# A change to a kernel

A Trainium2 kernel in raw Bass. Each change is traced through the code before it is run; then its result is given, and at the end why.

## The inputs

From the reference program:

~~~python
kernel_name = 'mk_seq_postln_d1_jaxref_r4_10acc4'
_drawn_inputs = setup_inputs
def setup_inputs(seed: int=0):
    np.random.seed(seed)
    _w = jnp.asarray
    def _L0_attn_setup():
        import jax, jax.numpy as jnp
        import numpy as np
        D_MODEL = 256
        D_STATE = 16
        D_CONV = 4
        EXPAND = 2
        D_INNER = EXPAND * D_MODEL
        DT_RANK = D_MODEL // 16
        BATCH = 4
        SEQ = 512
        key = jax.random.key(seed)
        ks = jax.random.split(key, 9)
        s = lambda k, shape, sc: jax.random.normal(k, shape, jnp.float32) * sc
        x = s(ks[0], (BATCH, SEQ, D_MODEL), 1.0)
        W_in = s(ks[1], (2 * D_INNER, D_MODEL), D_MODEL ** (-0.5))
        conv_w = s(ks[2], (D_INNER, D_CONV), D_CONV ** (-0.5))
        conv_b = s(ks[3], (D_INNER,), 0.02)
        W_xproj = s(ks[4], (DT_RANK + 2 * D_STATE, D_INNER), D_INNER ** (-0.5))
        W_dt = s(ks[5], (D_INNER, DT_RANK), DT_RANK ** (-0.5))
        b_dt = jax.random.uniform(ks[6], (D_INNER,), jnp.float32, -4.0, -1.0)
        A_log = jnp.log(jnp.tile(jnp.arange(1, D_STATE + 1, dtype=jnp.float32), (D_INNER, 1)))
        D_skip = jnp.ones((D_INNER,), jnp.float32)
        W_out = s(ks[7], (D_MODEL, D_INNER), D_INNER ** (-0.5))
        return dict(x=x, W_in=W_in, conv_w=conv_w, conv_b=conv_b, W_xproj=W_xproj, W_dt=W_dt, b_dt=b_dt, A_log=A_log, D_skip=D_skip, W_out=W_out)
    _L0_attn_in = _L0_attn_setup()
    def _L0_ffn_setup():
        import jax, jax.numpy as jnp
        import numpy as np
        DIM = 256
        HIDDEN = 768
        SCALE = 1.0 / 127.0
        def _dequant(w_int, dtype):
            return w_int.astype(dtype) * jnp.asarray(SCALE, dtype)
        key = jax.random.key(seed)
        k_x, k_g, k_u, k_d = jax.random.split(key, 4)
        x = jax.random.normal(k_x, (4, 512, DIM), dtype=jnp.float32)
        w_gate = jax.random.randint(k_g, (HIDDEN, DIM), -127, 128, dtype=jnp.int32)
        w_up = jax.random.randint(k_u, (HIDDEN, DIM), -127, 128, dtype=jnp.int32)
        w_down = jax.random.randint(k_d, (DIM, HIDDEN), -127, 128, dtype=jnp.int32)
        return {'x': x, 'w_gate': w_gate, 'w_up': w_up, 'w_down': w_down}
    _L0_ffn_in = _L0_ffn_setup()
    _d = {'L0_attn_x': _L0_attn_in['x'], 'L0_attn_W_in': _L0_attn_in['W_in'], 'L0_attn_conv_w': _L0_attn_in['conv_w'], 'L0_attn_conv_b': _L0_attn_in['conv_b'], 'L0_attn_W_xproj': _L0_attn_in['W_xproj'], 'L0_attn_W_dt': _L0_attn_in['W_dt'], 'L0_attn_b_dt': _L0_attn_in['b_dt'], 'L0_attn_A_log': _L0_attn_in['A_log'], 'L0_attn_D_skip': _L0_attn_in['D_skip'], 'L0_attn_W_out': _L0_attn_in['W_out'], 'L0_ffn_w_gate': _L0_ffn_in['w_gate'], 'L0_ffn_w_up': _L0_ffn_in['w_up'], 'L0_ffn_w_down': _L0_ffn_in['w_down']}
    _x0 = _d['L0_attn_x']
    _d['L0_attn_x'] = jax.random.normal(jax.random.fold_in(jax.random.key(seed), 1), (8, 1024, 256), dtype=_x0.dtype)
    del _x0
    return _d
def setup_inputs(seed=0):
    import zlib
    import numpy as np
    out = dict(_drawn_inputs(seed))
    spreads = {'L0_attn_D_skip': (1.0, 0.2)}
    factors = {'L0_attn_conv_b': 4.852}
    for name, (base, spread) in spreads.items():
        noise = np.random.default_rng([zlib.crc32(name.encode()), seed]).standard_normal(out[name].shape)
        drawn = base * np.exp(spread * noise) if base else spread * noise
        out[name] = jnp.asarray(drawn.astype(out[name].dtype))
    for name, factor in factors.items():
        out[name] = (out[name] * factor).astype(out[name].dtype)
    return out
~~~

## The kernel

This version passes the check below.

~~~python
from contextlib import ExitStack
import concourse.bass as bass
from concourse import mybir
P = 128
T = 512
TB = T // P
TS = 32
DM = 256
DI = 512
CB = DI // P
N = 16
R = 16
KW = 4
HD = 768
HB = HD // P
DH = DM // P
EPS = 1e-5
QUADS = CB * N // 4
STEPS = CB * N
EXP_LN_SET = "natural_log_exp_and_others"
ALU = mybir.AluOpType
ACT = mybir.ActivationFunctionType
F32 = mybir.dt.float32
I32 = mybir.dt.int32
PE_SIDE = {
    (0, 0): [("xi", 0)], (0, 1): [("gT", 0)], (0, 2): [("xi", 1)], (0, 3): [("gT", 1)],
    (1, 0): [("xi", 2)], (1, 1): [("gT", 2)], (1, 2): [("xi", 3)], (1, 3): [("gT", 3)],
    (2, 0): [("z", 0)], (2, 1): [("out", 0)], (2, 3): [("z", 1)],
    (3, 0): [("out", 1)], (3, 1): [("z", 2)], (3, 3): [("z", 3)],
    (4, 0): [("out", 2)], (4, 2): [("out", 3)], (5, 1): [("xproj", 0)],
    (5, 3): [("x1T", 0)], (6, 0): [("dt", 0)], (6, 1): [("dt", 1), ("x1T", 1)],
    (6, 2): [("dt", 2)], (6, 3): [("dt", 3)],
    (7, 1): [("gate", 0)], (7, 3): [("up", 0)], (8, 1): [("gate", 1)], (8, 3): [("up", 1)],
    (9, 1): [("gate", 2)], (9, 3): [("up", 2)], (10, 1): [("gate", 3)], (10, 3): [("up", 3)],
    (11, 1): [("gate", 4)], (11, 3): [("up", 4)], (12, 1): [("gate", 5)], (12, 3): [("up", 5)],
    (13, 2): [("down", 0)], (14, 0): [("down", 1)], (14, 2): [("down", 2)], (15, 1): [("down", 3)],
}
ACT_SIDE = {
    (0, 1): [("xi", 0)], (0, 2): [("gT", 0)], (0, 3): [("xi", 1)],
    (1, 0): [("gT", 1)], (1, 1): [("xi", 2)], (1, 2): [("gT", 2)], (1, 3): [("xi", 3)],
    (2, 0): [("gT", 3)], (2, 1): [("z", 0)], (3, 0): [("z", 1)], (3, 2): [("z", 2)],
    (4, 0): [("z", 3)],
    (5, 2): [("xproj", 0)], (6, 0): [("x1T", 0)], (6, 2): [("x1T", 1)],
    (7, 2): [("tanh", 0)], (8, 2): [("tanh", 1)], (9, 2): [("tanh", 2)], (10, 2): [("tanh", 3)],
    (11, 2): [("tanh", 4)], (12, 2): [("tanh", 5)],
    (13, 0): [("log", 0)], (14, 2): [("log", 1)],
}
SILU_QUAD = 4
SILU_ORDER = [
    ("side", 0), ("decay", 0), ("hT", 0), ("decay", 1), ("hT", 1), ("side", 1), ("decay", 2), ("side", 2),
    ("decay", 3), ("side", 3),
    ("u", 0), ("u", 1), ("hT", 2), ("u", 2), ("u", 3), ("hT", 3), ("sz", 0), ("sz", 1), ("hT", 4),
    ("sz", 2), ("sz", 3), ("decay", 4), ("side", 4), ("decay", 5), ("hT", 5), ("side", 5),
    ("decay", 6), ("hT", 6), ("side", 6), ("decay", 7), ("hT", 7), ("side", 7),
]
DVE_SIDE = {
    (0, 0): [("dt_half", 1)], (0, 2): [("conv", 0, 0)], (0, 3): [("conv", 0, 1)],
    (1, 0): [("conv", 1, 0), ("gate_y", 3)],
    (1, 1): [("conv", 1, 1)],
    (1, 2): [("norm2", 0), ("conv", 2, 0)], (1, 3): [("conv", 2, 1)],
    (2, 0): [("conv", 3, 0)], (2, 1): [("conv", 3, 1)], (2, 3): [("r1", 0)],
    (3, 1): [("r1", 1)], (4, 1): [("r1", 2)], (4, 3): [("r1", 3)], (5, 0): [("norm1", 0)],
    (5, 1): [("gate_y", 0)], (6, 1): [("xb", 0)], (6, 2): [("xb", 1)],
    (6, 3): [("xb", 2)], (7, 0): [("xb", 3)], (7, 1): [("min", 0)],
    (7, 3): [("gs", 0)], (8, 1): [("hid", 0)], (8, 3): [("gs", 1)], (9, 1): [("gate_y", 1), ("hid", 1)],
    (9, 3): [("gs", 2)], (10, 1): [("hid", 2)], (10, 3): [("gs", 3)], (11, 1): [("hid", 3)],
    (11, 3): [("gs", 4)], (12, 1): [("hid", 4)], (12, 3): [("gs", 5)], (13, 1): [("hid", 5), ("gate_y", 2)],
    (13, 3): [("dt_half", 0), ("min", 1)],
    (14, 0): [("r2", 0)], (14, 2): [("r2", 1)], (15, 0): [("r2", 2)], (15, 2): [("r2", 3)],
}
class Chunk:
    def __init__(self, row, half):
        self.row, self.half = row, half
    def __add__(self, d):
        return Chunk(self.row, self.half + d)
    @property
    def parity(self):
        return self.half % 2
    def count(self, per, i):
        return self.row * (2 * per) + (self.half * per + i)
    def tokens(self):
        return self.row * (2 * T) + self.half * T
def wait(eng, sem, value):
    if not isinstance(value, int) or value > 0:
        eng.wait_ge(sem, value)
def decay_bank(parity, i):
    return (i + parity) % 3
def decay_before(parity, i):
    if i >= 3:
        return i - 3
    bank = decay_bank(parity, i)
    return max(j for j in range(STEPS) if decay_bank(1 - parity, j) == bank) - STEPS
def mamba_ffn(nc, x, xT, W_inT, conv_w, conv_b, W_xT, W_dtT, b_dt, A_log, D_skip, W_outT,
              w_gT, w_uT, w_dT, out):
    ROWS = x.shape[0] // (2 * T)
    bc_dram = nc.dram_tensor("bc_scratch", [2 * N, T], F32, kind="Internal").ap()
    with ExitStack() as ctx:
        def sb(name, shape, dt=F32):
            return ctx.enter_context(nc.sbuf_tensor(name, shape, dt))
        def pb(name):
            return ctx.enter_context(nc.psum_tensor(name, [P, 512], F32))
        def sem(name):
            return ctx.enter_context(nc.semaphore(name))
        w_in = sb("w_in", [P, DH, 2 * DI])
        w_x = sb("w_x", [P, CB, R + 2 * N])
        w_dt = sb("w_dt", [R, DI])
        w_out = sb("w_out", [P, CB, DM])
        w_g = sb("w_g", [P, DH, HD])
        w_u = sb("w_u", [P, DH, HD])
        w_d = sb("w_d", [P, HB, DM])
        cw = sb("cw", [P, CB, KW])
        cbias = sb("cbias", [P, CB])
        bdt = sb("bdt", [P, CB])
        dsk = sb("dsk", [P, CB])
        a_neg = sb("a_neg", [P, CB, N])
        ident = sb("ident", [P, P])
        diag_d = sb("diag_d", [P, CB, P])
        of_token = sb("of_token", [P, TS])
        half_neg = sb("half_neg", [P, TB])
        eps = sb("eps", [P, TB])
        spare = sb("spare", [P, 1])
        xt = sb("xt", [P, 2, DH, T])
        res = sb("res", [P, TB, DM])
        xi = sb("xi", [P, 2, KW - 1 + T])
        hist = sb("hist", [P, CB, KW - 1])
        acc = sb("acc", [P, CB, T])
        u = sb("u", [P, 2, CB, T])
        dt = sb("dt", [P, CB, T])
        dtu = sb("dtu", [P, CB, T])
        sz = sb("sz", [P, TB, DI])
        b_all = sb("b_all", [P, N, T])
        c_col = sb("c_col", [P, 4, N])
        diag_c = sb("diag_c", [P, 4, N, TS])
        dbl = sb("dbl", [R + 2 * N, T])
        drive = sb("drive", [P, 4, 2, T])
        h = sb("h", [P, 2, T, 4])
        state = sb("state", [P, STEPS])
        hT = sb("hT", [P, 4, T])
        yg = sb("yg", [P, TB, DI])
        hid = sb("hid", [P, HB, T])
        stats = sb("stats", [P, 2, TB, 6])
        mv = sb("mv", [P, 2, TB, 2])
        var = sb("var", [P, 2, TB])
        rstd = sb("rstd", [P, 2, TB])
        decay = [pb(f"decay{i}") for i in range(3)]
        tp = [pb(f"tp{i}") for i in range(2)]
        yb = pb("yb")
        bx = pb("bx")
        by = pb("by")
        l_w = sem("l_w"); l_xt = [sem("l_xt0"), sem("l_xt1")]; l_res = sem("l_res")
        st_bc = sem("st_bc"); l_c = sem("l_c"); l_b = [sem(f"l_b{g}") for g in range(4)]
        st_out = sem("st_out")
        p_t = sem("p_t"); p_y = sem("p_y"); p_xi = sem("p_xi"); p_z = sem("p_z"); p_x = sem("p_x")
        p_dt = sem("p_dt"); p_gT = sem("p_gT"); p_out = sem("p_out"); p_x1T = sem("p_x1T")
        p_gate = sem("p_gate"); p_up = sem("p_up"); p_down = sem("p_down")
        a_da = sem("a_da"); a_ev = sem("a_ev"); a_xi = sem("a_xi"); a_u = sem("a_u"); a_z = sem("a_z")
        a_sz = sem("a_sz"); a_dbl = sem("a_dbl"); a_e = sem("a_e"); a_ln = sem("a_ln")
        a_gT = sem("a_gT"); a_x1T = sem("a_x1T"); a_th = sem("a_th"); a_set = sem("a_set")
        v_h = sem("v_h"); v_st = sem("v_st"); v_yg = sem("v_yg"); v_conv = sem("v_conv")
        v_xb = sem("v_xb"); v_mn = sem("v_mn"); v_dt = sem("v_dt"); v_dtu = sem("v_dtu")
        v_r1 = sem("v_r1"); v_s1 = sem("v_s1"); v_x1 = sem("v_x1"); v_gs = sem("v_gs")
        v_hid = sem("v_hid"); v_r2 = sem("v_r2"); v_s2 = sem("v_s2"); v_o = sem("v_o")
        v_set = sem("v_set")
        g_set = sem("g_set"); g_dr = sem("g_dr"); g_dc = sem("g_dc")
        g_n = [sem("g_n1"), sem("g_n2")]
        loads = [
            (w_in[:, :, :], W_inT.rearrange("(a p) n -> p a n", p=P)),
            (w_x[:, :, :], W_xT.rearrange("(a p) n -> p a n", p=P)),
            (w_dt[:, :], W_dtT),
            (w_out[:, :, :], W_outT.rearrange("(a p) n -> p a n", p=P)),
            (w_g[:, :, :].bitcast(I32), w_gT.rearrange("(a p) n -> p a n", p=P)),
            (w_u[:, :, :].bitcast(I32), w_uT.rearrange("(a p) n -> p a n", p=P)),
            (w_d[:, :, :].bitcast(I32), w_dT.rearrange("(a p) n -> p a n", p=P)),
            (cw[:, :, :], conv_w.rearrange("(a p) n -> p a n", p=P)),
            (cbias[:, :], conv_b),
            (bdt[:, :], b_dt),
            (dsk[:, :], D_skip),
            (a_neg[:, :, :], A_log.rearrange("(a p) n -> p a n", p=P)),
        ]
        ALL_LOADED = 16 * len(loads)
        SETUP_V = 8
        block = ctx.enter_context(nc.Block())
        @block.sync
        def _(eng):
            def load_xt(k):
                eng.dma_start(xt[:, k.parity, :, :],
                              xT[:, bass.ds(k.tokens(), T)].rearrange("(a p) t -> p a t", p=P))\
                   .then_inc(l_xt[k.parity], 16)
            def spread_bc(k):
                wait(eng, a_dbl, k.count(1, 1))
                eng.dma_start(bc_dram, dbl[R:R + 2 * N, :]).then_inc(st_bc, 16)
                wait(eng, st_bc, k.count(16, 16))
                for n in range(N):
                    g, s = n // 4, n % 4
                    eng.dma_start(c_col[s:P - 3 + s:4, g, :], bc_dram[N + n, :].rearrange("(b t) -> t b", t=TS),
                                  allow_slow_non_contiguous=True).then_inc(l_c, 16)
            def load_b(g):
                src = bc_dram[4 * g:4 * g + 4, :].rearrange("(o n) t -> o n t", o=1)
                eng.dma_start(b_all[:, 4 * g:4 * g + 4, :], src.to_broadcast([P, 4, T]))\
                   .then_inc(l_b[g], 16)
            def store(k):
                wait(eng, v_o, k.count(4, 4))
                eng.dma_start(out[bass.ds(k.tokens(), T), :].rearrange("(a p) d -> p a d", p=P),
                              res[:, :, :]).then_inc(st_out, 16)
            def load_res(k):
                wait(eng, st_out, k.count(16, 0))
                eng.dma_start(res[:, :, :],
                              x[bass.ds(k.tokens(), T), :].rearrange("(a p) d -> p a d", p=P))\
                   .then_inc(l_res, 16)
            def chunk(k, tail, head, more, late=True):
                if late:
                    store(k + -2)
                if tail:
                    load_res(k + -1)
                if head:
                    spread_bc(k + 1)
                if more:
                    if tail:
                        wait(eng, p_up, k.count(6, 0))
                    else:
                        wait(eng, p_z, k.count(4, 4))
                    load_xt(k + 2)
                if head:
                    for g in range(4):
                        wait(eng, g_dr, k.count(32, 24 + 2 * g + 2))
                        load_b(g)
            for dst, src in loads:
                eng.dma_start(dst, src).then_inc(l_w, 16)
            load_xt(Chunk(0, 0))
            load_xt(Chunk(0, 1))
            spread_bc(Chunk(0, 0))
            for g in range(4):
                load_b(g)
            for half in range(2):
                chunk(Chunk(0, half), half == 1, True, True, False)
            with eng.Fori(1, ROWS - 1) as row:
                for half in range(2):
                    chunk(Chunk(row, half), True, True, True)
            for half in range(2):
                chunk(Chunk(ROWS - 1, half), True, half == 0, False)
            kl = Chunk(ROWS - 1, 1)
            store(kl + -1)
            load_res(kl)
            store(kl)
            eng.wait_ge(st_out, 2 * ROWS * 16)
        @block.gpsimd
        def _(eng):
            def drive_unit(k, j):
                cb, n = j // 8, 2 * (j % 8)
                wait(eng, v_h, k.count(STEPS, 2 * (j - 4) + 2))
                if cb == 0 and n % 4 == 0:
                    wait(eng, l_b[n // 4], k.count(16, 16))
                if j % 16 == 0:
                    wait(eng, v_dtu, k.count(2, j // 16 + 1))
                src = dtu[:, cb, :].rearrange("p (o t) -> p o t", o=1).to_broadcast([P, 2, T])
                nc.gpsimd.tensor_tensor(drive[:, j % 4, :, :], src, b_all[:, n:n + 2, :],
                                        ALU.mult).then_inc(g_dr, 1)
            def diagonals(k, g):
                if g == 0:
                    wait(eng, l_c, k.count(16 * N, 16 * N))
                wait(eng, p_y, k.count(64, -64 + 4 * (12 + g) + 4))
                mask = of_token[:, :].rearrange("p (o t) -> p o t", o=1).to_broadcast([P, N, TS])
                col = c_col[:, g, :].rearrange("p (b o) -> p b o", o=1).to_broadcast([P, N, TS])
                nc.gpsimd.tensor_tensor(diag_c[:, g, :, :], mask, col, ALU.mult).then_inc(g_dc, 1)
            def inverse_std(k, norm):
                wait(eng, (v_s1, v_s2)[norm], k.count(8, 8))
                nc.gpsimd.tensor_tensor(var[:, norm, :], mv[:, norm, :, 1], eps[:, :], ALU.add)\
                  .then_inc(g_n[norm], 1)
                eng.wait_ge(g_n[norm], k.count(2, 1))
                nc.gpsimd.tensor_tensor(rstd[:, norm, :], var[:, norm, :], half_neg[:, :], ALU.pow)\
                  .then_inc(g_n[norm], 1)
            def chunk(k, tail, head, late=True):
                for q in range(QUADS):
                    drive_unit(k, 2 * q)
                    drive_unit(k, 2 * q + 1)
                    if q == 1 and late:
                        inverse_std(k + -2, 1)
                    if q == 4 and tail:
                        inverse_std(k + -1, 0)
                    if q in (0, 1):
                        diagonals(k, q + 2)
                    if q in (14, 15) and head:
                        diagonals(k + 1, q - 14)
            nc.gpsimd.memset(ident[:, :], 0.0).then_inc(g_set, 1)
            nc.gpsimd.memset(half_neg[:, :], -0.5).then_inc(g_set, 1)
            nc.gpsimd.memset(eps[:, :], EPS).then_inc(g_set, 1)
            nc.gpsimd.memset(of_token[:, :], 1.0).then_inc(g_set, 1)
            eng.wait_ge(g_set, 4)
            nc.gpsimd.affine_select(out=ident[:, :], in_=ident[:, :], compare_op=ALU.not_equal, fill=1.0,
                                    base=0, pattern=[[-1, P]], channel_multiplier=1).then_inc(g_set, 1)
            eng.wait_ge(g_set, 5)
            for base, sign in ((0, 1), (3, -1)):
                nc.gpsimd.affine_select(out=of_token[:, :], in_=of_token[:, :], compare_op=ALU.is_ge,
                                        fill=0.0, base=base, pattern=[[-4 * sign, TS]],
                                        channel_multiplier=sign).then_inc(g_set, 1)
                eng.wait_ge(g_set, 6 if sign > 0 else 7)
            diagonals(Chunk(0, 0), 0)
            diagonals(Chunk(0, 0), 1)
            for half in range(2):
                chunk(Chunk(0, half), half == 1, True, False)
            with eng.Fori(1, ROWS - 1) as row:
                for half in range(2):
                    chunk(Chunk(row, half), True, True)
            for half in range(2):
                chunk(Chunk(ROWS - 1, half), True, half == 0)
            inverse_std(Chunk(ROWS - 1, 0), 1)
            inverse_std(Chunk(ROWS - 1, 1), 0)
            inverse_std(Chunk(ROWS - 1, 1), 1)
        @block.scalar
        def _(eng):
            act = nc.scalar.activation
            def decay_step(k, i):
                cb, n = i // N, i % N
                wait(eng, v_h, k.count(STEPS, decay_before(k.parity, i) + 1))
                if i % 32 == 0:
                    wait(eng, v_dt, k.count(2, i // 32 + 1))
                act(decay[decay_bank(k.parity, i)][:, :], dt[:, cb, :], ACT.Exp,
                    scale=a_neg[:, cb, n:n + 1]).then_inc(a_da, 1)
            def evacuate(k, g):
                wait(eng, p_t, k.count(64, g + 1))
                wait(eng, p_y, k.count(64, g - 3))
                act(hT[:, g % 4, :], tp[g % 2][:, :], ACT.Copy).then_inc(a_ev, 1)
            def copy_xi(k, cb):
                wait(eng, p_xi, k.count(4, cb + 1))
                if cb >= 2:
                    wait(eng, v_conv, k.count(24, 6 * (cb - 1)))
                else:
                    wait(eng, v_dt, k.count(2, 0))
                act(xi[:, cb % 2, KW - 1:], bx[:, :], ACT.Copy).then_inc(a_xi, 1)
            def copy_z(k, tb):
                wait(eng, p_z, k.count(4, tb + 1))
                wait(eng, v_yg, k.count(4, 0))
                act(sz[:, tb, :], bx[:, :], ACT.Copy).then_inc(a_z, 1)
            def silu_u(k, cb):
                wait(eng, v_conv, k.count(24, 6 * (cb + 1)))
                wait(eng, p_y, k.count(64, -64))
                act(u[:, k.parity, cb, :], acc[:, cb, :], ACT.Silu).then_inc(a_u, 1)
            def silu_z(k, tb):
                eng.wait_ge(a_z, k.count(4, tb + 1))
                act(sz[:, tb, :], sz[:, tb, :], ACT.Silu).then_inc(a_sz, 1)
            def copy_dbl(k):
                wait(eng, p_x, k.count(1, 1))
                wait(eng, st_bc, k.count(16, 0))
                act(dbl[:, :], bx[0:R + 2 * N, :], ACT.Copy).then_inc(a_dbl, 1)
            def softplus_log(k, half):
                tmp = xi[:, :, 0:T]
                wait(eng, v_mn, k.count(2, half + 1))
                act(tmp, tmp, ACT.Exp).then_inc(a_e, 1)
                eng.wait_ge(a_e, k.count(2, half + 1))
                act(tmp, tmp, ACT.Ln, bias=1.0).then_inc(a_ln, 1)
            def copy_gT(k, cb):
                wait(eng, p_gT, k.count(4, cb + 1))
                act(hid[:, cb, :], by[:, :], ACT.Copy).then_inc(a_gT, 1)
            def copy_x1T(k, dh):
                wait(eng, p_x1T, k.count(2, dh + 1))
                act(xt[:, (k.parity + 1) % 2, dh, :], by[:, :], ACT.Copy).then_inc(a_x1T, 1)
            def tanh_gate(k, m):
                wait(eng, p_gate, k.count(6, m + 1))
                act(hid[:, m, :], bx[:, :], ACT.Tanh, scale=0.5).then_inc(a_th, 1)
            def side(k, q, j, tail, head):
                for what, i in ACT_SIDE.get((q, j), []):
                    if what == "xi" and head:
                        copy_xi(k + 1, i)
                    if what == "z":
                        copy_z(k, i)
                    if what == "xproj" and head:
                        copy_dbl(k + 1)
                    if what == "log" and head:
                        if i == 0:
                            nc.scalar.preload_act_table_set(EXP_LN_SET)
                        softplus_log(k + 1, i)
                    if what == "gT" and tail:
                        copy_gT(k + -1, i)
                    if what == "x1T" and tail:
                        copy_x1T(k + -1, i)
                    if what == "tanh" and tail:
                        tanh_gate(k + -1, i)
            def decays(k, q, j, head):
                i = 4 * q + 2 + j
                if i < STEPS:
                    decay_step(k, i)
                elif head:
                    decay_step(k + 1, i - STEPS)
            def evacuations(k, q, j, first):
                if q >= 1:
                    evacuate(k, 4 * (q - 1) + j)
                elif not first:
                    evacuate(k + -1, 60 + j)
            def silu_quads(k, q, tail, head):
                for step in SILU_ORDER:
                    what, i = step
                    if what == "decay":
                        decays(k, q + i // 4, i % 4, head)
                    if what == "hT":
                        evacuations(k, q + i // 4, i % 4, False)
                    if what == "side":
                        side(k, q + i // 4, i % 4, tail, head)
                    if what == "u" and head:
                        silu_u(k + 1, i)
                    if what == "sz":
                        silu_z(k, i)
            def chunk(k, tail, head, first=False):
                q = 0
                while q < QUADS:
                    if q == SILU_QUAD:
                        silu_quads(k, q, tail, head)
                        q += 2
                        continue
                    for j in range(4):
                        decays(k, q, j, head)
                        evacuations(k, q, j, first)
                        side(k, q, j, tail, head)
                    q += 1
            eng.wait_ge(l_w, ALL_LOADED)
            act(a_neg[:, :, :], a_neg[:, :, :], ACT.Exp).then_inc(a_set, 1)
            k0 = Chunk(0, 0)
            for cb in range(CB):
                copy_xi(k0, cb)
            for cb in range(CB):
                silu_u(k0, cb)
            copy_dbl(k0)
            nc.scalar.preload_act_table_set(EXP_LN_SET)
            for half in range(2):
                softplus_log(k0, half)
            eng.wait_ge(v_set, SETUP_V)
            decay_step(k0, 0)
            decay_step(k0, 1)
            for half in range(2):
                chunk(Chunk(0, half), half == 1, True, half == 0)
            with eng.Fori(1, ROWS - 1) as row:
                for half in range(2):
                    chunk(Chunk(row, half), True, True)
            for half in range(2):
                chunk(Chunk(ROWS - 1, half), True, half == 0)
            kl = Chunk(ROWS - 1, 1)
            for g in range(60, 64):
                evacuate(kl, g)
            for cb in range(CB):
                copy_gT(kl, cb)
            for dh in range(DH):
                copy_x1T(kl, dh)
            for m in range(HB):
                tanh_gate(kl, m)
        @block.vector
        def _(eng):
            tt, ts, stt = nc.vector.tensor_tensor, nc.vector.tensor_scalar, nc.vector.scalar_tensor_tensor
            def scan(k, i):
                q = i // 4
                wait(eng, a_da, k.count(STEPS, i + 1))
                if i % 2 == 0:
                    wait(eng, g_dr, k.count(32, i // 2 + 1))
                if i % 4 == 0:
                    wait(eng, p_t, k.count(64, 4 * (q - 1)))
                start = 0.0
                if k.parity:
                    start = state[:, i:i + 1]
                    if i == 0:
                        eng.wait_ge(v_st, k.count(QUADS // 2, QUADS // 2))
                elif i % 4 == 0 and q >= 2:
                    eng.wait_ge(v_st, k.count(QUADS // 2, q - 1))
                nc.vector.tensor_tensor_scan(h[:, q % 2, :, i % 4], decay[decay_bank(k.parity, i)][:, :],
                                             drive[:, (i // 2) % 4, i % 2, :], start, ALU.mult, ALU.add)\
                  .then_inc(v_h, 1)
            def save_state(k, q):
                eng.wait_ge(v_h, k.count(STEPS, 4 * q + 4))
                nc.vector.tensor_copy(state[:, 4 * q:4 * q + 4], h[:, q % 2, T - 1, :]).then_inc(v_st, 1)
            def gate_y(k, cb):
                wait(eng, p_y, k.count(64, 16 * (cb + 1)))
                if cb == 0:
                    wait(eng, a_sz, k.count(4, 4))
                    wait(eng, p_gT, k.count(4, 0))
                cols = slice(cb * P, (cb + 1) * P)
                tt(yg[:, :, cols], yb[:, :].rearrange("p (a c) -> p a c", c=P), sz[:, :, cols], ALU.mult)\
                    .then_inc(v_yg, 1)
            def conv(k, cb, part):
                s = cb % 2
                done = 6 * cb
                if part == 0:
                    wait(eng, v_conv, k.count(24, done))
                    wait(eng, v_dtu, k.count(2, 0))
                    if k.parity:
                        nc.vector.tensor_copy(xi[:, s, 0:KW - 1], hist[:, cb, :]).then_inc(v_conv, 1)
                    else:
                        nc.vector.memset(xi[:, s, 0:KW - 1], 0.0).then_inc(v_conv, 1)
                    wait(eng, a_xi, k.count(4, cb + 1))
                    wait(eng, a_u, k.count(4, 0))
                    eng.wait_ge(v_conv, k.count(24, done + 1))
                    nc.vector.tensor_copy(hist[:, cb, :], xi[:, s, T:T + KW - 1])\
                      .then_inc(v_conv, 1)
                    ts(acc[:, cb, :], xi[:, s, 3:3 + T], cw[:, cb, 3:4], cbias[:, cb:cb + 1],
                       ALU.mult, ALU.add).then_inc(v_conv, 1)
                    taps = (2,)
                else:
                    taps = (1, 0)
                for tap in taps:
                    eng.wait_ge(v_conv, k.count(24, done + 5 - tap))
                    stt(acc[:, cb, :], xi[:, s, tap:tap + T], cw[:, cb, tap:tap + 1], acc[:, cb, :],
                        ALU.mult, ALU.add).then_inc(v_conv, 1)
            def add_bias(k, cb):
                wait(eng, p_dt, k.count(4, cb + 1))
                if cb == 0:
                    wait(eng, a_u, k.count(4, 4))
                ts(acc[:, cb, :], bx[:, :], bdt[:, cb:cb + 1], None, ALU.add).then_inc(v_xb, 1)
            def clamp(k, half):
                eng.wait_ge(v_xb, k.count(4, 2 * half + 2))
                if half == 1:
                    eng.wait_ge(v_dt, k.count(2, 1))
                else:
                    eng.wait_ge(v_conv, k.count(24, 24))
                ts(xi[:, :, 0:T], acc[:, 2 * half:2 * half + 2, :], 40.0, None, ALU.min).then_inc(v_mn, 1)
            def dt_half(k, half):
                two = slice(2 * half, 2 * half + 2)
                wait(eng, a_ln, k.count(2, half + 1))
                wait(eng, a_da, k.count(STEPS, -STEPS + 32 * (half + 1)))
                tt(dt[:, two, :], acc[:, two, :], xi[:, :, 0:T], ALU.max).then_inc(v_dt, 1)
                eng.wait_ge(v_dt, k.count(2, half + 1))
                wait(eng, a_u, k.count(4, 4))
                wait(eng, g_dr, k.count(32, -32 + 16 * (half + 1)))
                tt(dtu[:, two, :], dt[:, two, :], u[:, k.parity, two, :], ALU.mult).then_inc(v_dtu, 1)
            def add_and_stats(k, tb, norm, ready, bank, done, stat):
                wait(eng, ready, k.count(4, tb + 1))
                if norm == 0 and tb == 0:
                    wait(eng, l_res, k.count(16, 16))
                tt(res[:, tb, :], bank[:, 0:DM], res[:, tb, :], ALU.add).then_inc(done, 1)
                eng.wait_ge(done, k.count(4, tb + 1))
                nc.vector.bn_stats(stats[:, norm, tb, :], res[:, tb, :]).then_inc(stat, 1)
                eng.wait_ge(stat, k.count(8, 2 * tb + 1))
                nc.vector.memset(spare[:, :], 0.0)
                nc.vector.bn_aggr(mv[:, norm, tb, :], stats[:, norm, tb, :]).then_inc(stat, 1)
            def normalise(k, norm, done):
                wait(eng, g_n[norm], k.count(2, 2))
                for tb in range(TB):
                    ts(res[:, tb, :], res[:, tb, :], mv[:, norm, tb, 0:1], rstd[:, norm, tb:tb + 1],
                       ALU.subtract, ALU.mult).then_inc(done, 1)
            def gate_silu(k, m):
                wait(eng, a_th, k.count(6, m + 1))
                stt(hid[:, m, :], hid[:, m, :], 1.0, bx[:, :], ALU.add, ALU.mult).then_inc(v_gs, 1)
            def hidden(k, m):
                wait(eng, p_up, k.count(6, m + 1))
                eng.wait_ge(v_gs, k.count(6, m + 1))
                tt(hid[:, m, :], by[:, :], hid[:, m, :], ALU.mult).then_inc(v_hid, 1)
            def side(k, q, j, tail, head, first, late):
                for what, i, *part in DVE_SIDE.get((q, j), []):
                    if what == "dt_half":
                        if i == 1:
                            dt_half(k, 1)
                        elif head:
                            dt_half(k + 1, 0)
                    if what == "conv" and head:
                        conv(k + 1, i, part[0])
                    if what == "gate_y":
                        if i < 3:
                            gate_y(k, i)
                        elif not first:
                            gate_y(k + -1, 3)
                    if what == "xb" and head:
                        add_bias(k + 1, i)
                    if what == "min" and head:
                        clamp(k + 1, i)
                    if what == "r1" and tail:
                        add_and_stats(k + -1, i, 0, p_out, by, v_r1, v_s1)
                    if what == "norm1" and tail:
                        normalise(k + -1, 0, v_x1)
                    if what == "gs" and tail:
                        gate_silu(k + -1, i)
                    if what == "hid" and tail:
                        hidden(k + -1, i)
                    if what == "r2" and tail:
                        add_and_stats(k + -1, i, 1, p_down, (by, bx)[i % 2], v_r2, v_s2)
                    if what == "norm2" and late:
                        normalise(k + -2, 1, v_o)
            def chunk(k, tail, head, first=False, late=True):
                for q in range(QUADS):
                    for j in range(4):
                        scan(k, 4 * q + j)
                        side(k, q, j, tail, head, first, late)
                    if not k.parity:
                        save_state(k, q)
            eng.wait_ge(l_w, ALL_LOADED)
            for w, s in ((w_g, 1.0 / 127.0), (w_u, 1.0 / 127.0)):
                ts(w[:, :, :], w[:, :, :].bitcast(I32), s, None, ALU.mult).then_inc(v_set, 1)
            ts(w_d[:, :, :], w_d[:, :, :].bitcast(I32), 1.0 / 127.0, 0.5, ALU.mult, ALU.mult)\
                .then_inc(v_set, 1)
            eng.wait_ge(g_set, 5)
            for cb in range(CB):
                ts(diag_d[:, cb, :], ident[:, :], dsk[:, cb:cb + 1], None, ALU.mult).then_inc(v_set, 1)
            eng.wait_ge(a_set, 1)
            ts(a_neg[:, :, :], a_neg[:, :, :], -1.0, None, ALU.mult).then_inc(v_set, 1)
            k0 = Chunk(0, 0)
            for cb in range(CB):
                conv(k0, cb, 0)
                conv(k0, cb, 1)
            for cb in range(CB):
                add_bias(k0, cb)
            clamp(k0, 0)
            dt_half(k0, 0)
            clamp(k0, 1)
            for half in range(2):
                chunk(Chunk(0, half), half == 1, True, half == 0, False)
            with eng.Fori(1, ROWS - 1) as row:
                for half in range(2):
                    chunk(Chunk(row, half), True, True)
            for half in range(2):
                chunk(Chunk(ROWS - 1, half), True, half == 0)
            kl = Chunk(ROWS - 1, 1)
            normalise(kl + -1, 1, v_o)
            gate_y(kl, 3)
            for tb in range(TB):
                add_and_stats(kl, tb, 0, p_out, by, v_r1, v_s1)
            normalise(kl, 0, v_x1)
            for m in range(HB):
                gate_silu(kl, m)
                hidden(kl, m)
            for tb in range(TB):
                add_and_stats(kl, tb, 1, p_down, (by, bx)[tb % 2], v_r2, v_s2)
            normalise(kl, 1, v_o)
        @block.tensor
        def _(eng):
            mm = nc.tensor.matmul
            def transposes(k, g):
                q, f = g // 4, g % 4
                if f == 0:
                    wait(eng, v_h, k.count(STEPS, 4 * q + 4))
                wait(eng, a_ev, k.count(64, g - 1))
                for b in range(4):
                    t0 = (4 * f + b) * TS
                    last = nc.tensor.transpose(tp[g % 2][:, b * P:(b + 1) * P],
                                               h[:, q % 2, t0:t0 + TS, :].rearrange("p t s -> p (t s)"), ident[:, :])
                last.then_inc(p_t, 1)
            def skip_term(k, cb):
                wait(eng, v_yg, k.count(4, cb))
                wait(eng, a_u, k.count(4, 4))
                for tb in range(TB):
                    mm(yb[:, tb * P:(tb + 1) * P], u[:, k.parity, cb, tb * P:(tb + 1) * P],
                       diag_d[:, cb, :], start=tb == 0, stop=False, skip_group_check=True)
            def sum_states(k, g):
                q, f = g // 4, g % 4
                if g % 16 == 0:
                    skip_term(k, g // 16)
                if g < 16 and f == 0:
                    wait(eng, g_dc, k.count(4, q + 1))
                wait(eng, a_ev, k.count(64, g + 1))
                for b in range(4):
                    last = mm(yb[b * TS:(b + 1) * TS, f * P:(f + 1) * P], diag_c[:, q % 4, 4 * f + b, :],
                              hT[:, g % 4, b * P:(b + 1) * P], start=False, stop=q % 4 == 3,
                              skip_group_check=True)
                last.then_inc(p_y, 1)
            def product(bank, pairs, done):
                for i, (lhsT, rhs) in enumerate(pairs):
                    last = mm(bank, lhsT, rhs, start=i == 0, stop=i == len(pairs) - 1)
                last.then_inc(done, 1)
            def in_xi(k, cb, tail_before):
                if cb == 0:
                    wait(eng, l_xt[k.parity], k.row * 16 + (k.half // 2 + 1) * 16)
                    if tail_before:
                        wait(eng, v_r2, k.count(4, -8))
                    else:
                        wait(eng, v_xb, k.count(4, 0))
                else:
                    wait(eng, a_xi, k.count(4, cb))
                product(bx[:, :], [(w_in[:, d, cb * P:(cb + 1) * P], xt[:, k.parity, d, :])
                                   for d in range(DH)], p_xi)
            def in_z(k, tb, head):
                if tb == 0 and head:
                    wait(eng, a_xi, k.count(4, 8))
                if tb == 0 and not head:
                    wait(eng, v_r2, k.count(4, -4))
                if tb > 0:
                    wait(eng, a_z, k.count(4, tb))
                product(bx[:, :], [(xt[:, k.parity, d, tb * P:(tb + 1) * P], w_in[:, d, DI:2 * DI])
                                   for d in range(DH)], p_z)
            def x_proj(k, z_before):
                wait(eng, a_z, z_before)
                wait(eng, a_xi, k.count(4, 4))
                wait(eng, a_u, k.count(4, 4))
                product(bx[0:R + 2 * N, :], [(w_x[:, c, :], u[:, k.parity, c, :]) for c in range(CB)], p_x)
            def dt_proj(k, cb):
                if cb == 0:
                    wait(eng, a_dbl, k.count(1, 1))
                else:
                    wait(eng, v_xb, k.count(4, cb))
                product(bx[:, :], [(w_dt[:, cb * P:(cb + 1) * P], dbl[0:R, :])], p_dt)
            def turn_gated(k, cb):
                wait(eng, v_yg, k.count(4, cb + 1))
                if cb == 0:
                    wait(eng, v_r2, k.count(4, -1))
                else:
                    wait(eng, a_gT, k.count(4, cb))
                for tb in range(TB):
                    last = nc.tensor.transpose(by[:, tb * P:(tb + 1) * P],
                                               yg[:, tb, cb * P:(cb + 1) * P], ident[:, :])
                last.then_inc(p_gT, 1)
            def out_proj(k, tb):
                if tb == 0:
                    wait(eng, a_gT, k.count(4, 4))
                else:
                    wait(eng, v_r1, k.count(4, tb))
                product(by[:, 0:DM], [(hid[:, c, tb * P:(tb + 1) * P], w_out[:, c, :])
                                      for c in range(CB)], p_out)
            def turn_x1(k, dh):
                if dh == 0:
                    wait(eng, v_x1, k.count(4, 4))
                else:
                    wait(eng, a_x1T, k.count(2, 1))
                for tb in range(TB):
                    last = nc.tensor.transpose(by[:, tb * P:(tb + 1) * P],
                                               res[:, tb, dh * P:(dh + 1) * P], ident[:, :])
                last.then_inc(p_x1T, 1)
            def gate_up(k, m, weight, bank, done):
                x1 = xt[:, (k.parity + 1) % 2, :, :]
                product(bank[:, :], [(weight[:, d, m * P:(m + 1) * P], x1[:, d, :])
                                     for d in range(DH)], done)
            def gate(k, m, before):
                if m == 0:
                    wait(eng, a_x1T, k.count(2, 2))
                    wait(eng, *before)
                else:
                    wait(eng, v_gs, k.count(6, m))
                gate_up(k, m, w_g, bx, p_gate)
            def up(k, m):
                if m == 0:
                    wait(eng, a_x1T, k.count(2, 2))
                else:
                    wait(eng, v_hid, k.count(6, m))
                gate_up(k, m, w_u, by, p_up)
            def down(k, tb):
                if tb < 2:
                    wait(eng, v_hid, k.count(6, 6))
                else:
                    wait(eng, v_r2, k.count(4, tb - 1))
                product((by, bx)[tb % 2][:, 0:DM], [(hid[:, m, tb * P:(tb + 1) * P], w_d[:, m, :])
                                                    for m in range(HB)], p_down)
            def side(k, q, j, tail, head, tail_before):
                for what, i in PE_SIDE.get((q, j), []):
                    if what == "xi" and head:
                        in_xi(k + 1, i, tail_before)
                    if what == "z":
                        in_z(k, i, head)
                    if what == "xproj" and head:
                        x_proj(k + 1, k.count(4, 4))
                    if what == "dt" and head:
                        dt_proj(k + 1, i)
                    if what == "gT" and tail:
                        turn_gated(k + -1, i)
                    if what == "out" and tail:
                        out_proj(k + -1, i)
                    if what == "x1T" and tail:
                        turn_x1(k + -1, i)
                    if what == "gate" and tail:
                        gate(k + -1, i, (v_xb, (k + 1).count(4, 4)) if head else (a_z, k.count(4, 4)))
                    if what == "up" and tail:
                        up(k + -1, i)
                    if what == "down" and tail:
                        down(k + -1, i)
            def chunk(k, tail, head, first=False, second=False):
                for q in range(QUADS):
                    for j in range(4):
                        g = 4 * (q - 1) + j
                        if g >= 0:
                            transposes(k, g)
                        elif not first:
                            transposes(k + -1, 64 + g)
                        side(k, q, j, tail, head, not (first or second))
                        if g >= 1:
                            sum_states(k, g - 1)
                        elif not first:
                            sum_states(k + -1, 63 + g)
            eng.wait_ge(l_w, ALL_LOADED)
            eng.wait_ge(g_set, 5)
            eng.wait_ge(v_set, SETUP_V)
            k0 = Chunk(0, 0)
            for cb in range(CB):
                in_xi(k0, cb, False)
            x_proj(k0, 0)
            for cb in range(CB):
                dt_proj(k0, cb)
            for half in range(2):
                chunk(Chunk(0, half), half == 1, True, half == 0, half == 1)
            with eng.Fori(1, ROWS - 1) as row:
                for half in range(2):
                    chunk(Chunk(row, half), True, True)
            for half in range(2):
                chunk(Chunk(ROWS - 1, half), True, half == 0)
            kl = Chunk(ROWS - 1, 1)
            for g in range(60, 64):
                transposes(kl, g)
                sum_states(kl, g - 1)
            sum_states(kl, 63)
            for cb in range(CB):
                turn_gated(kl, cb)
            for tb in range(TB):
                out_proj(kl, tb)
            for dh in range(DH):
                turn_x1(kl, dh)
            for m in range(HB):
                gate(kl, m, (v_r2, kl.count(4, 0)))
                up(kl, m)
            for tb in range(TB):
                down(kl, tb)
def kernel(L0_attn_x, L0_attn_W_in, L0_attn_conv_w, L0_attn_conv_b, L0_attn_W_xproj, L0_attn_W_dt,
           L0_attn_b_dt, L0_attn_A_log, L0_attn_D_skip, L0_attn_W_out, L0_ffn_w_gate, L0_ffn_w_up,
           L0_ffn_w_down):
    import numpy as np
    import concourse.bacc as bacc
    from concourse.bass_utils import run_bass_kernel_spmd
    def columns(v):
        return np.asarray(v).reshape(-1, P).T
    x = np.ascontiguousarray(L0_attn_x).reshape(-1, DM)
    arrays = {
        "x": x, "xT": x.T, "W_inT": L0_attn_W_in.T, "conv_w": L0_attn_conv_w, "conv_b": columns(L0_attn_conv_b),
        "W_xT": L0_attn_W_xproj.T, "W_dtT": L0_attn_W_dt.T, "b_dt": columns(L0_attn_b_dt), "A_log": L0_attn_A_log,
        "D_skip": columns(L0_attn_D_skip), "W_outT": L0_attn_W_out.T, "w_gT": L0_ffn_w_gate.T,
        "w_uT": L0_ffn_w_up.T, "w_dT": L0_ffn_w_down.T,
    }
    arrays = {f"in_{k}": np.ascontiguousarray(v) for k, v in arrays.items()}
    nc = bacc.Bacc("TRN2", target_bir_lowering=False, num_devices=1)
    args = [nc.dram_tensor(k, v.shape, mybir.dt.from_np(v.dtype), kind="ExternalInput").ap()
            for k, v in arrays.items()]
    out = nc.dram_tensor("out", x.shape, F32, kind="ExternalOutput").ap()
    mamba_ffn(nc, *args, out)
    got = run_bass_kernel_spmd(nc, [arrays], core_ids=[0]).results[0]["out"]
    return got.reshape(L0_attn_x.shape)
~~~

## The check

Each version is built for the chip and then run in the instruction-level simulator with its race detector on. The run must end, and the outputs must be finite and agree with the reference within bounds. A version can fail by a data race, a semaphore race, a deadlock, NaN or inf, wrong values, a read of memory that it has not written, or a refusal by the build. The simulator fills memory that was never written with NaN and refuses most reads of bytes that still belong to an earlier tile.

## Change 1, to the kernel above

~~~diff
--- before.py
+++ after.py
@@ -4,6 +4,7 @@
 P = 128
 T = 512
 TB = T // P
+G = 32
 TS = 32
 DM = 256
 DI = 512
@@ -103,7 +104,7 @@
             return ctx.enter_context(nc.semaphore(name))
         w_in = sb("w_in", [P, DH, 2 * DI])
         w_x = sb("w_x", [P, CB, R + 2 * N])
-        w_dt = sb("w_dt", [R, DI])
+        w_dt = sb("w_dt", [P, DI])
         w_out = sb("w_out", [P, CB, DM])
         w_g = sb("w_g", [P, DH, HD])
         w_u = sb("w_u", [P, DH, HD])
@@ -131,7 +132,7 @@
         b_all = sb("b_all", [P, N, T])
         c_col = sb("c_col", [P, 4, N])
         diag_c = sb("diag_c", [P, 4, N, TS])
-        dbl = sb("dbl", [R + 2 * N, T])
+        dbl = sb("dbl", [P, 2, P])
         drive = sb("drive", [P, 4, 2, T])
         h = sb("h", [P, 2, T, 4])
         state = sb("state", [P, STEPS])
@@ -166,7 +167,7 @@
         loads = [
             (w_in[:, :, :], W_inT.rearrange("(a p) n -> p a n", p=P)),
             (w_x[:, :, :], W_xT.rearrange("(a p) n -> p a n", p=P)),
-            (w_dt[:, :], W_dtT),
+            *[(w_dt[G * b:G * b + R, :], W_dtT) for b in range(TB)],
             (w_out[:, :, :], W_outT.rearrange("(a p) n -> p a n", p=P)),
             (w_g[:, :, :].bitcast(I32), w_gT.rearrange("(a p) n -> p a n", p=P)),
             (w_u[:, :, :].bitcast(I32), w_uT.rearrange("(a p) n -> p a n", p=P)),
@@ -188,8 +189,10 @@
                    .then_inc(l_xt[k.parity], 16)
             def spread_bc(k):
                 wait(eng, a_dbl, k.count(1, 1))
-                eng.dma_start(bc_dram, dbl[R:R + 2 * N, :]).then_inc(st_bc, 16)
-                wait(eng, st_bc, k.count(16, 16))
+                for b in range(TB):
+                    eng.dma_start(bc_dram[:, b * P:(b + 1) * P], dbl[b * G:(b + 1) * G, 1, :])\
+                       .then_inc(st_bc, 16)
+                wait(eng, st_bc, k.count(16 * TB, 16 * TB))
                 for n in range(N):
                     g, s = n // 4, n % 4
                     eng.dma_start(c_col[s:P - 3 + s:4, g, :], bc_dram[N + n, :].rearrange("(b t) -> t b", t=TS),
@@ -340,8 +343,8 @@
                 act(sz[:, tb, :], sz[:, tb, :], ACT.Silu).then_inc(a_sz, 1)
             def copy_dbl(k):
                 wait(eng, p_x, k.count(1, 1))
-                wait(eng, st_bc, k.count(16, 0))
-                act(dbl[:, :], bx[0:R + 2 * N, :], ACT.Copy).then_inc(a_dbl, 1)
+                wait(eng, st_bc, k.count(16 * TB, 0))
+                act(dbl[:, :, :].rearrange("p a t -> p (a t)"), bx[:, 0:2 * P], ACT.Copy).then_inc(a_dbl, 1)
             def softplus_log(k, half):
                 tmp = xi[:, :, 0:T]
                 wait(eng, v_mn, k.count(2, half + 1))
@@ -673,13 +676,24 @@
                 wait(eng, a_z, z_before)
                 wait(eng, a_xi, k.count(4, 4))
                 wait(eng, a_u, k.count(4, 4))
-                product(bx[0:R + 2 * N, :], [(w_x[:, c, :], u[:, k.parity, c, :]) for c in range(CB)], p_x)
+                for part, rows in enumerate((slice(0, G), slice(R, R + 2 * N))):
+                    for c in range(CB):
+                        for b in range(TB):
+                            last = mm(bx[b * G:(b + 1) * G, part * P:(part + 1) * P], w_x[:, c, rows],
+                                      u[:, k.parity, c, b * P:(b + 1) * P], start=c == 0, stop=c == CB - 1)
+                last.then_inc(p_x, 1)
             def dt_proj(k, cb):
                 if cb == 0:
                     wait(eng, a_dbl, k.count(1, 1))
                 else:
                     wait(eng, v_xb, k.count(4, cb))
-                product(bx[:, :], [(w_dt[:, cb * P:(cb + 1) * P], dbl[0:R, :])], p_dt)
+                mm(bx[:, 0:P], w_dt[0:R, cb * P:(cb + 1) * P], dbl[0:R, 0, :], start=True, stop=True)
+                for b in range(1, TB):
+                    for c in range(P // G):
+                        last = mm(bx[c * G:(c + 1) * G, b * P:(b + 1) * P],
+                                  w_dt[b * G:b * G + R, cb * P + c * G:cb * P + (c + 1) * G],
+                                  dbl[b * G:b * G + R, 0, :], start=True, stop=True)
+                last.then_inc(p_dt, 1)
             def turn_gated(k, cb):
                 wait(eng, v_yg, k.count(4, cb + 1))
                 if cb == 0:
~~~

### Trace

1. The hunks in order.
- Constant `G = 32` is added.
- `w_dt` goes from [16, 512] to [128, 512].
- `dbl` goes from [48, 512] to [128, 2, 128].
- `loads` now holds four copies of W_dtT, at partitions 0, 32, 64 and 96 (semaphore `l_w`).
- `spread_bc` issues four DMAs into `bc_dram`, and `st_bc` rises by 64 per chunk.
- `copy_dbl` has a new `st_bc` target and reads `bx[:, 0:256]` (`a_dbl`).
- `x_proj` becomes 32 matmuls into bank `bx` with M=32, N=128 (`p_x`).
- `dt_proj` becomes one matmul plus twelve with K=16, M=32, N=128 into bank `bx` (`p_dt`).

2. Loads. The list grows from 12 to 15 entries, and `ALL_LOADED = 16 * len(loads)` becomes 240. ScalarE, VectorE and TensorE all use that name. Copy b writes partitions 32b..32b+15, so 32b+16..32b+31 stay unwritten. Does anything read those? The operands are `w_dt[0:R, ...]` and `w_dt[b * G:b * G + R, ...]`, which are only the loaded rows. `w_dt` keeps 2048 bytes per partition and `dbl` falls from 2048 to 1024, so space is not at risk.

3. `x_proj` values. Part 0 uses w_x columns 0:32, giving 16 dt rows and the first 16 rows of B. Part 1 uses 16:48, giving B and C. Block b puts tokens 128b..128b+127 on partitions 32b..32b+31, at columns 0:128 or 128:256. First trip: part 0, c=0, b=0..3, each with start and each in another quadrant. Middle: c=1, b=2 adds in quadrant 2, whose bits at columns 0:128 were set by c=0. Last: part 1, c=3, b=3, then `p_x` += 1.

4. Does the second start damage the first result? Part 1, c=0, b clears the written bits of the whole bank in quadrant b. By then part 0 of that quadrant has had all four c terms. The Trainium skill's PSUM page states that the clear touches bits and not data, and that groups in different quadrants of one bank are independent. Columns 0:128 therefore keep finished sums. Four groups are open at once in one bank, but on disjoint quadrants. How finely the group check distinguishes them is not visible, so no refusal is drawn from it.

5. Concurrency within `x_proj`. Every operand has K=128, so all row groups are used, and only column tiles differ. Different column tiles may write disjoint partitions of one bank together. This is also the shape of `sum_states`, with outputs `yb[b * TS:(b + 1) * TS, ...]`. No conflict there.

6. `copy_dbl`. It reads 128 partitions by 256 columns, all written by the 8 output blocks after `p_x`. Its output is viewed as [128, 256], which matches. Its WAR against the DMA readers: for k=1 the target is `k.count(64, 0)` = 64, meaning all four transfers of chunk 0. For row 1, half 0 it is 128, both earlier chunks. The WAR against PE's earlier `dt_proj` reads of `dbl` is covered by `p_x`, which comes later in PE's in-order matmul stream.

7. `spread_bc`. Chunk 0 waits for 64, chunk 1 for 128, the last chunk (15) for 1024. Four DMAs of 16 each are all required, and nothing of the next chunk is in flight, so a partial count cannot satisfy the wait. Block b copies `dbl[32b:32b+32, 1, :]` to 32 DRAM rows at columns 128b. Rows 0..15 are B and 16..31 are C, as `bc_dram[N + n, :]` and `load_b` expect. The transfers write disjoint DRAM columns. Every other use of `st_bc` was rescaled.

8. `dt_proj` values. For b=0, rows 0..15 and all 128 channels go to columns 0:128. For b=1..3 and c=0..3, weights at partitions 32b, channels cb·128+32c..+31, output on partitions 32c, columns 128b. That covers the whole [128, 512] bank. Both operands start on the same partition, and 32, 64 and 96 are legal. Each matmul opens and closes its own group, so cleared bits cost nothing. Values taken one at a time are right.

9. May those matmuls really be taken one at a time? The row tile follows the operands' start partition, and the column tile follows the output's. For cb=0 the stream is: b=0 on row tile 0 into quadrants 0..3; then (row 1, col 0), (1,1), (1,2), (1,3), (2,0), (2,1), ... (3,3). All write bank `bx`. The TensorE page says that matmuls on distinct tiles run concurrently, with starts about 4 ns apart. A stream of N=128 columns lasts at least 53 ns. The writers (1,0) and (2,0) are four instructions apart, with different row groups and different column groups, so their array tiles do not block each other.

10. Does anything separate (1,0) from (2,0)? Only `last.then_inc(p_dt, 1)` exists, after (3,3); no wait stands inside the loops. Queue order remains. The PSUM page states that different row tiles cannot access one bank at the same time and that software must synchronise them. Two such writes from one tiling mode into one bank × quadrant raise the collision error at 4 or more fp32 columns. Here there are 128 columns, and (1,0), (2,0), (3,0) all land in quadrant 0 of `bx`. Disjoint columns do not help, because the conflict is by bank × quadrant. The old `product(bx[:, :], ...)` used row tile 0 alone and had no such pair.

11. Remaining places. `add_bias` reads `bx` after `p_dt`, and matmuls complete in program order, so VectorE does not meet a live write. The next `dt_proj` waits on `v_xb`. No wait was removed and no new cycle appears: `p_x` and `p_dt` still rise by 1 per call.

12. Weighing. Loads, semaphore totals, layout and values all close. What stays open is the twelve tiled matmuls of `dt_proj`, where row tiles 1, 2 and 3 write the same bank and quadrants with nothing ordering them. It is met first in the prologue, at `dt_proj(k0, 0)`, and recurs in each call. The forecast is a PSUM bank conflict reported as a race. The doubt is whether the detector looks at row tiles within one engine. A refusal over the interleaved groups of `x_proj` is the lesser possibility.

Verdict before the run: it fails with a data race (chance of passing: 27 in 100).

### Result

The version failed with a data race.

~~~text
PsumBankConflict: PSUM bank conflict (core 0): PE WRITE(bx) and the earlier PE WRITE(bx) both use PSUM bank 6, partitions 0-31, and nothing orders them: the earlier instruction is PE instruction #42 and engine PE is only synchronized with PE instructions through #40. PSUM collision: two Tensor Engine matmuls from different row tiles (stationary operands at SBUF partitions 32 and 64, tiling mode 32x32) write the same PSUM bank quadrant (partitions 0-31 and 0-31) without ordering. The PE array runs different row tiles of one tiling mode concurrently; on trn2 this is NRT error 1004 (PSUM_COLLISION) at 4 or more fp32 columns per matmul and silently wrong sums at 1-2 columns.
Prior Instruction I-6808 :  PE Matmult out=[dt.float32@bx_set+128:[[512, 32], [1, 128]]] in=[dt.float32@dbl_set+8192:[[256, 16], [1, 128]], dt.float32@w_dt_set+16384:[[512, 16], [1, 32]]] start_tensor_calc=True stop_tensor_calc=True tile_size=(32, 32) tile_position=(32, 0) 
Current Instruction I-6812 :  PE Matmult out=[dt.float32@bx_set+256:[[512, 32], [1, 128]]] in=[dt.float32@dbl_set+16384:[[256, 16], [1, 128]], dt.float32@w_dt_set+32768:[[512, 16], [1, 32]]] start_tensor_calc=True stop_tensor_calc=True tile_size=(32, 32) tile_position=(64, 0) 
~~~

## Trying a fix

Step 10 found this fault. PE #42 (I-6808) and I-6812 are (1,0) and (2,0) of `dt_proj(k0, 0)`; `in_xi` and `x_proj` fill #1 to #40. Here each row tile is made to wait for the previous one's completion. Only `bx` is free here, so a semaphore fits.

~~~diff
--- before.py
+++ after.py
@@ -154,5 +154,5 @@
         p_t = sem("p_t"); p_y = sem("p_y"); p_xi = sem("p_xi"); p_z = sem("p_z"); p_x = sem("p_x")
         p_dt = sem("p_dt"); p_gT = sem("p_gT"); p_out = sem("p_out"); p_x1T = sem("p_x1T")
-        p_gate = sem("p_gate"); p_up = sem("p_up"); p_down = sem("p_down")
+        p_gate = sem("p_gate"); p_up = sem("p_up"); p_down = sem("p_down"); p_row = sem("p_row")
         a_da = sem("a_da"); a_ev = sem("a_ev"); a_xi = sem("a_xi"); a_u = sem("a_u"); a_z = sem("a_z")
         a_sz = sem("a_sz"); a_dbl = sem("a_dbl"); a_e = sem("a_e"); a_ln = sem("a_ln")
@@ -688,6 +688,8 @@
                 else:
                     wait(eng, v_xb, k.count(4, cb))
-                mm(bx[:, 0:P], w_dt[0:R, cb * P:(cb + 1) * P], dbl[0:R, 0, :], start=True, stop=True)
+                last = mm(bx[:, 0:P], w_dt[0:R, cb * P:(cb + 1) * P], dbl[0:R, 0, :], start=True, stop=True)
                 for b in range(1, TB):
+                    last.then_inc(p_row, 1)
+                    eng.wait_ge(p_row, k.count((TB - 1) * CB, (TB - 1) * cb + b))
                     for c in range(P // G):
                         last = mm(bx[c * G:(c + 1) * G, b * P:(b + 1) * P],
~~~

Each block's last matmul raises `p_row`, and the next row tile waits for it, so `bx` never has two row tiles in flight. The count is 3 per call and 12 per chunk: block b of call cb waits for 3·cb + b. The awaited increment always precedes its wait, so no deadlock arises. `p_dt` still rises once per call. The remaining doubts are whether the last matmul's completion is credited to its column neighbours, and a later fault not yet reached. Chance of passing: 89 in 100.

The patched version passed the check.

The run confirms the cause and the `x_proj` reshaping; the patched version was not run on a chip. The patch cures the fault: each row tile waits on `p_row` until the one before has finished. Only the last matmuls of blocks 0 to 2 raise `p_row`; that of block 3 raises `p_dt` alone, which gives the 3 per call. It gives up the overlap between the blocks of `dt_proj` and keeps the layout and column tiles. The first wait, b=0 before b=1, may be more order than needed: the message did not name that pair, and no run tested it alone.

## Why change 1 failed

The deciding rule stands in the Trainium skill's PSUM page and in the message: different row tiles of one tiling mode must not write one bank quadrant concurrently, and the software must order them.

Before the change, `product(bx[:, :], [(w_dt[:, cb * P:(cb + 1) * P], dbl[0:R, :])], p_dt)` issued one matmul per `cb`, at row tile 0, so no second row tile existed.

A chip would be harmed too: 128 fp32 columns is above the 4 at which error 1004 was measured.

The trace in hindsight. The forecast was right. Steps 9 and 10 decided it, by the true cause.

Step 9 is false where it says "different row groups and different column groups": the row groups differ, but both matmuls sit at column tile 0, as step 10's shared quadrant 0 requires.

The first result settles step 12's doubt: the detector does compare row tiles within one engine. It also shows that the build accepted the interleaved groups of `x_proj`. The patched version keeps those groups and all thirteen matmuls of each `dt_proj` call, and passes, so the loads, semaphore totals and values that the trace had closed also held in the run.

To carry over. When a matmul is split so that its operands start at different SBUF partitions (0, 32, 64, 96), check that no two row tiles of one tiling mode write the same PSUM bank and 32-partition quadrant without ordering; disjoint columns do not separate them.
